# A change to a kernel

A Trainium2 kernel in Tile for eight cores. Each change is traced through the code before it is run; then its result is given, and at the end why.

## The inputs

From the reference program:

~~~python
kernel_name = 'mk_prb_d1_jaxref_r8_709e4a'
_drawn_inputs = setup_float32
def setup_float32(seed: int=0):
    np.random.seed(seed)
    _w = jnp.asarray
    def _L0_attn_setup():
        import jax, jax.numpy as jnp
        import numpy as np
        B, S, D = (4, 256, 256)
        H, HD = (16, 128)
        key = jax.random.key(0)
        ks = jax.random.split(key, 5)
        sd = 1.0 / np.sqrt(D)
        return {'hidden_states': jax.random.normal(ks[0], (B, S, D), dtype=jnp.float32), 'Wq': jax.random.uniform(ks[1], (D, H * HD), jnp.float32, -sd, sd), 'Wk': jax.random.uniform(ks[2], (D, H * HD), jnp.float32, -sd, sd), 'Wv': jax.random.uniform(ks[3], (D, H * HD), jnp.float32, -sd, sd), 'Wo': jax.random.uniform(ks[4], (H * HD, D), jnp.float32, -sd, sd)}
    _L0_attn_in = _L0_attn_setup()
    def _L0_ffn_setup():
        import jax, jax.numpy as jnp
        import numpy as np
        HID = 256
        INTER = 1024
        NEXP = 8
        TOPK = 2
        EPS = 1e-05
        def _mock_fused_moe(x, selected_experts, routing_weights, expert_weight):
            y = jnp.einsum('bsh,hd->bsd', x, expert_weight)
            scale = routing_weights.sum(axis=-1, keepdims=True)
            return y * scale
        key = jax.random.key(0)
        ks = jax.random.split(key, 6)
        s = lambda fan_in: 1.0 / np.sqrt(fan_in)
        return {'hidden_states': jax.random.normal(ks[0], (4, 512, HID), dtype=jnp.float32), 'gate_w': jax.random.uniform(ks[1], (HID, NEXP), jnp.float32, -s(HID), s(HID)), 'up_w': jax.random.uniform(ks[2], (HID, INTER), jnp.float32, -s(HID), s(HID)), 'down_w': jax.random.uniform(ks[3], (INTER, HID), jnp.float32, -s(INTER), s(INTER)), 'expert_weight': jax.random.normal(ks[4], (HID, HID), dtype=jnp.float32), 'ln_gamma': jnp.ones((HID,), jnp.float32), 'ln_beta': jnp.zeros((HID,), jnp.float32)}
    _L0_ffn_in = _L0_ffn_setup()
    _d = {'L0_attn_hidden_states': _L0_attn_in['hidden_states'], 'L0_attn_Wq': _L0_attn_in['Wq'], 'L0_attn_Wk': _L0_attn_in['Wk'], 'L0_attn_Wv': _L0_attn_in['Wv'], 'L0_attn_Wo': _L0_attn_in['Wo'], 'L0_ffn_gate_w': _L0_ffn_in['gate_w'], 'L0_ffn_up_w': _L0_ffn_in['up_w'], 'L0_ffn_down_w': _L0_ffn_in['down_w'], 'L0_ffn_expert_weight': _L0_ffn_in['expert_weight'], 'L0_ffn_ln_gamma': _L0_ffn_in['ln_gamma'], 'L0_ffn_ln_beta': _L0_ffn_in['ln_beta']}
    _x0 = _d['L0_attn_hidden_states']
    _d['L0_attn_hidden_states'] = jax.random.normal(jax.random.fold_in(jax.random.key(0), 1), (4, 1024, 256), dtype=_x0.dtype)
    del _x0
    return _d
def setup_float32(seed=0):
    import zlib
    import numpy as np
    out = dict(_drawn_inputs(seed))
    spreads = {'L0_ffn_ln_gamma': (1.0, 0.2), 'L0_ffn_ln_beta': (0.0, 0.1)}
    factors = {}
    for name, (base, spread) in spreads.items():
        noise = np.random.default_rng([zlib.crc32(name.encode()), seed]).standard_normal(out[name].shape)
        drawn = base * np.exp(spread * noise) if base else spread * noise
        out[name] = jnp.asarray(drawn.astype(out[name].dtype))
    for name, factor in factors.items():
        out[name] = (out[name] * factor).astype(out[name].dtype)
    return out
def setup_inputs():
    return {k: jnp.asarray(v).astype(jnp.bfloat16) for k, v in setup_float32(0).items()}
~~~

## The kernel

This version passes the check below.

~~~python
import concourse.bass as bass
from concourse import mybir
from concourse.libnrt import (
    PhysicalAddress,
    get_dma_mask_from_physical,
    logical_to_physical_core_id,
)
BF = mybir.dt.bfloat16
F32 = mybir.dt.float32
ACTF = mybir.ActivationFunctionType
ALU = mybir.AluOpType
POOL = mybir.EngineType.Pool
S = 1024
NT = 8
D = 256
NH = 8
HD = 128
CH = 512
SCALE = HD ** -0.5
EPS = 1e-5
ALL = [list(range(8))]
def input_shard_spec():
    return {
        "L0_attn_hidden_states": (("core_a", "core_b"), None, None),
        "L0_attn_Wq": (None, "hbm"),
        "L0_attn_Wk": (None, "hbm"),
        "L0_attn_Wv": (None, "hbm"),
        "L0_attn_Wo": ("hbm", None),
    }
def send_to_rank0(tc, cc, sem, recv, slot_ap, part):
    nc = tc.nc
    for arm in tc.SwitchCoreId([POOL]):
        lg, node = arm.logical, arm.node_id_4
        rank = lg % 8
        n128 = lg % 128
        target = logical_to_physical_core_id(n128 - rank, node & 1, trn_type="TRN2")
        pa = PhysicalAddress.from_phys(target)
        mask = get_dma_mask_from_physical(arm.pa.phys, target)
        cc.remote_dma(
            slot_ap(rank), part, remote_sem=sem, pid=pa.pnc,
            routing_id=arm.pa.rid, dma_engine_mask=mask,
        )
        if rank == 0:
            total = 0
            for r in range(8):
                src = logical_to_physical_core_id(n128 + r, node & 1, trn_type="TRN2")
                total += bin(get_dma_mask_from_physical(src, target)).count("1")
            cc.wait_inc(sem, total, acquire=[recv])
def kernel(tc, ins, outs):
    nc = tc.nc
    x = ins["L0_attn_hidden_states"]
    out = outs[0]
    wq, wk, wv, wo = (ins["L0_attn_W" + c] for c in "qkvo")
    from contextlib import ExitStack
    with ExitStack() as es:
        const = es.enter_context(tc.sbuf_pool(name="const", bufs=1))
        work = es.enter_context(tc.sbuf_pool(name="work", bufs=3))
        ps = es.enter_context(tc.psum_pool(name="ps", bufs=1))
        pid = nc.partition_id()
        half = pid % 2
        nc.scalar.preload_act_table_set("natural_log_exp_and_others")
        xt = const.tile([128, NT, D], BF, name="xt")
        for t in range(0, NT, 2):
            nc.sync.dma_start(out=xt[:, t:t + 2, :], in_=x[0, t * 128:(t + 2) * 128, :].rearrange("(t p) d -> p t d", p=128))
        wq_s = const.tile([128, 2, 1024], BF, name="wq_s")
        wk_s = const.tile([128, 2, 1024], BF, name="wk_s")
        wv_s = const.tile([128, 2, 1024], BF, name="wv_s")
        for w_s, w in ((wv_s, wv), (wq_s, wq), (wk_s, wk)):
            nc.scalar.dma_start(out=w_s[:], in_=w[:, :].rearrange("(k p) n -> p k n", p=128))
        up_s = const.tile([128, 2, 1024], BF, name="up_s")
        nc.sync.dma_start(out=up_s[:], in_=ins["L0_ffn_up_w"][:, :].rearrange("(k p) n -> p k n", p=128))
        eg_s = const.tile([128, 2, 264], BF, name="eg_s")
        nc.sync.dma_start(out=eg_s[:, :, 0:256], in_=ins["L0_ffn_expert_weight"][:, :].rearrange("(k p) n -> p k n", p=128))
        nc.sync.dma_start(out=eg_s[:, :, 256:264], in_=ins["L0_ffn_gate_w"][:, :].rearrange("(k p) n -> p k n", p=128))
        dn_s = const.tile([128, 8, 256], BF, name="dn_s")
        nc.sync.dma_start(out=dn_s[:], in_=ins["L0_ffn_down_w"][:, :].rearrange("(k p) n -> p k n", p=128))
        wo_s = const.tile([128, 8, 256], BF, name="wo_s")
        nc.sync.dma_start(out=wo_s[:], in_=wo[:, :].rearrange("(k p) n -> p k n", p=128))
        gam = const.tile([128, 256], BF, name="gam")
        bet = const.tile([128, 256], BF, name="bet")
        nc.scalar.dma_start(out=gam[:], in_=ins["L0_ffn_ln_gamma"][:].partition_broadcast(128))
        nc.scalar.dma_start(out=bet[:], in_=ins["L0_ffn_ln_beta"][:].partition_broadcast(128))
        xf = const.tile([128, 4, D], BF, name="xf")
        for c in range(2):
            nc.sync.dma_start(
                out=xf[:, 2 * c:2 * c + 2, :],
                in_=x[0, bass.ds(c * 512 + half * 256, 256), :].rearrange("(t p) d -> p t d", p=128),
            )
        ident = const.tile([128, 128], BF, name="ident")
        nc.gpsimd.memset(ident[:], 1.0)
        nc.gpsimd.affine_select(out=ident[:], in_=ident[:], pattern=[[1, 128]], compare_op=ALU.is_equal, fill=0.0, base=0, channel_multiplier=-1)
        vaug = const.tile([128, NT, NH, 130], BF, name="vaug")
        nc.gpsimd.memset(vaug[:, :, :, 128:130], 1.0)
        resf = const.tile([128, NT, 256], BF, name="resf")
        nc.gpsimd.memset(resf[:], 0.0)
        epst = const.tile([128, 1], F32, name="epst")
        nc.gpsimd.memset(epst[:], EPS)
        recv = [const.tile([128, 8, 4, 256], BF, name=f"recv{c}") for c in range(2)]
        for c in range(2):
            nc.gpsimd.memset(recv[c][:].bitcast(F32), 0.0)
        cc = es.enter_context(tc.collective(replica_groups=ALL, shared_outs=[recv[0][:], recv[1][:]], sems=2))
        xnT = const.tile([128, 2, S], BF, name="xnT")
        xfT = const.tile([128, 2, 512], BF, name="xfT")
        qT = const.tile([128, NH, S], BF, name="qT")
        kT = const.tile([128, NH, S], BF, name="kT")
        oT = const.tile([128, NH, S], BF, name="oT")
        hT = const.tile([128, 8, 512], BF, name="hT")
        def rstd_of(var_ap, n, tag):
            r = work.tile([128, n], F32, name=tag)
            nc.scalar.activation(out=r[:], in_=var_ap, func=ACTF.Ln, bias=epst[:])
            nc.scalar.activation(out=r[:], in_=r[:], func=ACTF.Exp, scale=-0.5)
            return r
        def layernorm(t0):
            n = 2
            mv = work.tile([128, n, 2], F32, name="mv")
            for i in range(n):
                st = work.tile([128, 6], F32, name="st")
                nc.vector.bn_stats(out=st[:], in_=xt[:, t0 + i, :])
                nc.vector.bn_aggr(out=mv[:, i, :], in_=st[:])
            r = rstd_of(mv[:, :, 1], n, "rs")
            pt = ps.tile([128, 2, 2, 128], BF, name="tp", tag="tp", bufs=1)
            for i in range(n):
                xn = work.tile([128, D], BF, name="xn")
                nc.vector.tensor_scalar(out=xn[:], in0=xt[:, t0 + i, :], scalar1=mv[:, i, 0:1], scalar2=r[:, i:i + 1], op0=ALU.subtract, op1=ALU.mult)
                for k in range(2):
                    nc.tensor.transpose(pt[:, k, i, :], xn[:, k * 128:(k + 1) * 128], ident[:])
            nc.vector.tensor_copy(out=xnT[:, :, t0 * 128:(t0 + 2) * 128], in_=pt[:].rearrange("p k i q -> p k (i q)"))
        def proj_qk(h, c):
            for w_s, dst in ((wq_s, qT), (wk_s, kT)):
                p = ps.tile([128, CH], F32, name="pj", tag="pj", bufs=2)
                for k in range(2):
                    nc.tensor.matmul(p[:], lhsT=w_s[:, k, h * 128:(h + 1) * 128], rhs=xnT[:, k, c * CH:(c + 1) * CH], start=k == 0, stop=k == 1)
                nc.vector.tensor_copy(out=dst[:, h, c * CH:(c + 1) * CH], in_=p[:])
        def proj_v(t, g):
            p = ps.tile([128, CH], F32, name="pj", tag="pj", bufs=2)
            for k in range(2):
                nc.tensor.matmul(p[:], lhsT=xnT[:, k, t * 128:(t + 1) * 128], rhs=wv_s[:, k, g * 512:(g + 1) * 512], start=k == 0, stop=k == 1)
            nc.scalar.copy(out=vaug[:, t, g * 4:(g + 1) * 4, 0:128], in_=p[:].rearrange("p (h d) -> p h d", h=4))
        def scores(h, c):
            blocks = {}
            groups = [[(j, 0)] for j in range(4 * c)]
            d = 4 * c
            groups += [[(d, 0)], [(d + 1, 1), (d + 3, 3)], [(d + 2, 2)]]
            for g in groups:
                sp = ps.tile([128, CH], F32, name="sp", tag="sp", bufs=3)
                pt = work.tile([128, CH], BF, name="pt", tag="pt", bufs=16)
                o = 0
                for (j, q0) in g:
                    w = CH - q0 * 128
                    nc.tensor.matmul(sp[:, o:o + w], lhsT=kT[:, h, j * 128:(j + 1) * 128], rhs=qT[:, h, c * CH + q0 * 128:(c + 1) * CH], start=True, stop=True)
                    for q in range(q0, 4):
                        blocks[j, q] = pt[:, o + (q - q0) * 128:o + (q - q0 + 1) * 128]
                    o += w
                nc.scalar.activation(out=pt[:, 0:o], in_=sp[:, 0:o], func=ACTF.Exp, scale=SCALE)
                for (j, q0) in g:
                    if j >= d:
                        b = blocks[j, q0]
                        nc.gpsimd.affine_select(out=b, in_=b, pattern=[[1, 128]], compare_op=ALU.is_ge, fill=0.0, base=0, channel_multiplier=-1)
            return blocks
        def pv(h, c, blocks):
            tp = ps.tile([128, CH], BF, name="tp", tag="tp", bufs=1)
            for qp in range(2):
                op = ps.tile([128, 2, 256], F32, name="op", tag="op", bufs=2)
                for i in range(2):
                    q = qp * 2 + i
                    js = list(range(4 * c + q + 1))
                    for j in js:
                        nc.tensor.matmul(op[:, i, 0:129], lhsT=blocks[j, q], rhs=vaug[:, j, h, 0:129], start=j == 0, stop=j == js[-1])
                rl = work.tile([128, 2], F32, name="rl")
                nc.vector.reciprocal(out=rl[:], in_=op[:, :, 128])
                ob = work.tile([128, 2, 128], BF, name="ob")
                nc.vector.tensor_tensor(out=ob[:], in0=op[:, :, 0:128], in1=rl[:].unsqueeze(2).broadcast_to([128, 2, 128]), op=ALU.mult)
                for i in range(2):
                    nc.tensor.transpose(tp[:, (qp * 2 + i) * 128:(qp * 2 + i + 1) * 128], ob[:, i, :], ident[:])
            nc.vector.tensor_copy(out=oT[:, h, c * CH:(c + 1) * CH], in_=tp[:])
        def ffn(c):
            cs = slice(c * 256, (c + 1) * 256)
            nc.vector.tensor_copy(out=xfT[:, :, cs], in_=xnT[:, :, bass.ds(c * 512 + half * 256, 256)])
            for m in range(8):
                p = ps.tile([128, 256], F32, name="pj", tag="pj", bufs=2)
                for k in range(2):
                    nc.tensor.matmul(p[:], lhsT=up_s[:, k, m * 128:(m + 1) * 128], rhs=xfT[:, k, cs], start=k == 0, stop=k == 1)
                r = work.tile([128, 256], BF, name="relu")
                nc.scalar.activation(out=r[:], in_=p[:], func=ACTF.Relu)
                nc.vector.tensor_tensor(out=hT[:, m, cs], in0=r[:], in1=r[:], op=ALU.mult)
            for t in (2 * c, 2 * c + 1):
                ts = slice(t * 128, (t + 1) * 128)
                pe_ = ps.tile([128, 264], F32, name="pj", tag="pj", bufs=2)
                for k in range(2):
                    nc.tensor.matmul(pe_[:], lhsT=xfT[:, k, ts], rhs=eg_s[:, k, :], start=k == 0, stop=k == 1)
                lg = work.tile([128, 8], F32, name="lg")
                nc.vector.tensor_copy(out=lg[:], in_=pe_[:, 256:264])
                top = work.tile([128, 8], F32, name="top")
                nc.vector.max(out=top[:], in_=lg[:])
                sc = work.tile([128, 1], F32, name="sc")
                nc.vector.tensor_tensor(out=sc[:], in0=top[:, 0:1], in1=top[:, 1:2], op=ALU.add)
                moe = work.tile([128, 256], F32, name="moe")
                nc.scalar.activation(out=moe[:], in_=pe_[:, 0:256], func=ACTF.Copy, scale=sc[:])
                pd = ps.tile([128, 256], F32, name="pj", tag="pj", bufs=2)
                for m in range(8):
                    nc.tensor.matmul(pd[:], lhsT=hT[:, m, ts], rhs=dn_s[:, m, :], start=m == 0, stop=m == 7)
                y = work.tile([128, 256], F32, name="y")
                nc.vector.tensor_tensor(out=y[:], in0=pd[:], in1=moe[:], op=ALU.add)
                st = work.tile([128, 6], F32, name="st2")
                mv = work.tile([128, 2], F32, name="mv2")
                nc.vector.bn_stats(out=st[:], in_=y[:])
                nc.vector.bn_aggr(out=mv[:], in_=st[:])
                r = rstd_of(mv[:, 1:2], 1, "rs2")
                nc.vector.tensor_scalar(out=y[:], in0=y[:], scalar1=mv[:, 0:1], scalar2=r[:], op0=ALU.subtract, op1=ALU.mult)
                nc.gpsimd.tensor_tensor(out=y[:], in0=y[:], in1=gam[:], op=ALU.mult)
                nc.gpsimd.tensor_tensor(out=y[:], in0=y[:], in1=bet[:], op=ALU.add)
                nc.vector.tensor_tensor(out=resf[:, bass.ds(c * 4 + half * 2 + (t - 2 * c), 1), :], in0=y[:].unsqueeze(1), in1=xf[:, t:t + 1, :], op=ALU.add)
        part = const.tile([128, NT, 256], BF, name="part")
        def wo_chunk(c):
            for t in range(4 * c, 4 * c + 4):
                p = ps.tile([128, 256], F32, name="pj", tag="pj", bufs=2)
                for h in range(NH):
                    nc.tensor.matmul(p[:], lhsT=oT[:, h, t * 128:(t + 1) * 128], rhs=wo_s[:, h, :], start=h == 0, stop=h == NH - 1)
                nc.vector.tensor_tensor(out=part[:, t, :], in0=p[:], in1=resf[:, t, :], op=ALU.add)
        def finish(c):
            send_to_rank0(tc, cc, cc.sems[c], recv[c][:], lambda r: recv[c][:, r, :, :], part[:, 4 * c:4 * c + 4, :])
            for b in range(4):
                o = work.tile([128, 4, 256], BF, name="fin", bufs=4)
                nc.vector.tensor_tensor(out=o[:], in0=recv[c][:, 2 * b, :, :], in1=recv[c][:, 2 * b + 1, :, :], op=ALU.add)
                nc.sync.dma_start(out=out[b, c * 512:(c + 1) * 512, :].rearrange("(t p) d -> p t d", p=128), in_=o[:])
        for c in range(2):
            layernorm(4 * c)
            layernorm(4 * c + 2)
            for t in range(4 * c, 4 * c + 4):
                for g in range(2):
                    proj_v(t, g)
            proj_qk(0, c)
            prev = None
            for h in range(NH):
                b = scores(h, c)
                if h + 1 < NH:
                    proj_qk(h + 1, c)
                if prev is not None:
                    pv(h - 1, c, prev)
                prev = b
            ffn(c)
            pv(NH - 1, c, prev)
            wo_chunk(c)
            finish(c)
~~~

## The check

Each version is built for the chip and then run in the instruction-level simulator with its race detector on. The run must end, and the outputs must be finite and agree with the reference within bounds. A version can fail by a data race, a semaphore race, a deadlock, NaN or inf, wrong values, a read of memory that it has not written, or a refusal by the build. The simulator fills memory that was never written with NaN and refuses most reads of bytes that still belong to an earlier tile. Tile gives a tile its slot at its first write; tiles of one tag take their slots in the order in which the code first writes them, while other ready work may be reordered; a deadlock over slots is found when the kernel is built.

## Change 1, to the kernel above

~~~diff
--- before.py
+++ after.py
@@ -1,3 +1,4 @@
+from contextlib import ExitStack
 import concourse.bass as bass
 from concourse import mybir
 from concourse.libnrt import (
@@ -10,6 +11,7 @@
 ACTF = mybir.ActivationFunctionType
 ALU = mybir.AluOpType
 POOL = mybir.EngineType.Pool
+PE = mybir.EngineType.PE
 S = 1024
 NT = 8
 D = 256
@@ -27,23 +29,24 @@
         "L0_attn_Wv": (None, "hbm"),
         "L0_attn_Wo": ("hbm", None),
     }
-def send_to_rank0(tc, cc, sem, recv, slot_ap, part):
-    nc = tc.nc
+def rank0_phys(arm):
+    lg, node = arm.logical, arm.node_id_4
+    return logical_to_physical_core_id(lg % 128 - lg % 8, node & 1, trn_type="TRN2")
+def send_to_rank0(tc, cc, sem, slot_ap, part):
     for arm in tc.SwitchCoreId([POOL]):
-        lg, node = arm.logical, arm.node_id_4
-        rank = lg % 8
-        n128 = lg % 128
-        target = logical_to_physical_core_id(n128 - rank, node & 1, trn_type="TRN2")
+        target = rank0_phys(arm)
         pa = PhysicalAddress.from_phys(target)
-        mask = get_dma_mask_from_physical(arm.pa.phys, target)
         cc.remote_dma(
-            slot_ap(rank), part, remote_sem=sem, pid=pa.pnc,
-            routing_id=arm.pa.rid, dma_engine_mask=mask,
+            slot_ap(arm.logical % 8), part, remote_sem=sem, pid=pa.pnc,
+            routing_id=arm.pa.rid, dma_engine_mask=get_dma_mask_from_physical(arm.pa.phys, target),
         )
-        if rank == 0:
+def wait_on_rank0(tc, cc, sem, recv):
+    for arm in tc.SwitchCoreId([POOL]):
+        if arm.logical % 8 == 0:
+            target = rank0_phys(arm)
             total = 0
             for r in range(8):
-                src = logical_to_physical_core_id(n128 + r, node & 1, trn_type="TRN2")
+                src = logical_to_physical_core_id(arm.logical % 128 + r, arm.node_id_4 & 1, trn_type="TRN2")
                 total += bin(get_dma_mask_from_physical(src, target)).count("1")
             cc.wait_inc(sem, total, acquire=[recv])
 def kernel(tc, ins, outs):
@@ -51,194 +54,288 @@
     x = ins["L0_attn_hidden_states"]
     out = outs[0]
     wq, wk, wv, wo = (ins["L0_attn_W" + c] for c in "qkvo")
-    from contextlib import ExitStack
     with ExitStack() as es:
         const = es.enter_context(tc.sbuf_pool(name="const", bufs=1))
         work = es.enter_context(tc.sbuf_pool(name="work", bufs=3))
         ps = es.enter_context(tc.psum_pool(name="ps", bufs=1))
+        nc.scalar.preload_act_table_set("natural_log_exp_and_others")
+        xt = const.tile([128, NT, D], BF, name="xt")
+        def load_x(t):
+            nc.sync.dma_start(out=xt[:, t:t + 2, :], in_=x[0, t * 128:(t + 2) * 128, :].rearrange("(t p) d -> p t d", p=128))
+        def weight(eng, name, w, parts=1):
+            t = const.tile([128, w.shape[0] // 128, w.shape[1]], BF, name=name)
+            n = w.shape[1] // parts
+            for i in range(parts):
+                eng.dma_start(out=t[:, :, i * n:(i + 1) * n], in_=w[:, i * n:(i + 1) * n].rearrange("(k p) n -> p k n", p=128))
+            return t
+        load_x(0)
+        load_x(2)
+        wv_s = weight(nc.scalar, "wv_s", wv, 2)
+        wq_s = weight(nc.sync, "wq_s", wq)
+        wk_s = weight(nc.scalar, "wk_s", wk)
+        load_x(4)
+        load_x(6)
         pid = nc.partition_id()
         half = pid % 2
-        nc.scalar.preload_act_table_set("natural_log_exp_and_others")
-        xt = const.tile([128, NT, D], BF, name="xt")
-        for t in range(0, NT, 2):
-            nc.sync.dma_start(out=xt[:, t:t + 2, :], in_=x[0, t * 128:(t + 2) * 128, :].rearrange("(t p) d -> p t d", p=128))
-        wq_s = const.tile([128, 2, 1024], BF, name="wq_s")
-        wk_s = const.tile([128, 2, 1024], BF, name="wk_s")
-        wv_s = const.tile([128, 2, 1024], BF, name="wv_s")
-        for w_s, w in ((wv_s, wv), (wq_s, wq), (wk_s, wk)):
-            nc.scalar.dma_start(out=w_s[:], in_=w[:, :].rearrange("(k p) n -> p k n", p=128))
-        up_s = const.tile([128, 2, 1024], BF, name="up_s")
-        nc.sync.dma_start(out=up_s[:], in_=ins["L0_ffn_up_w"][:, :].rearrange("(k p) n -> p k n", p=128))
+        epst = const.tile([128, 1], F32, name="epst")
+        nc.vector.memset(epst[:], EPS)
+        warm = const.tile([128, 512], BF, name="warm")
+        nc.vector.memset(warm[:], 0.0)
+        ident = const.tile([128, 128], BF, name="ident")
+        nc.gpsimd.memset(ident[:], 1.0)
+        nc.gpsimd.affine_select(out=ident[:], in_=ident[:], pattern=[[1, 128]], compare_op=ALU.is_equal, fill=0.0, base=0, channel_multiplier=-1)
+        vaug = const.tile([128, NT, NH, 130], BF, name="vaug")
+        nc.gpsimd.memset(vaug[:, :, :, 128:130], 1.0)
+        resf = const.tile([128, NT, 256], BF, name="resf")
+        nc.gpsimd.memset(resf[:].bitcast(F32), 0.0)
+        recv0 = const.tile([128, 8, 4, 256], BF, name="recv0")
+        recv1 = const.tile([128, 4, 8, 256], BF, name="recv1")
+        nc.gpsimd.memset(recv0[:].bitcast(F32), 0.0)
+        nc.gpsimd.memset(recv1[:].bitcast(F32), 0.0)
+        cc = es.enter_context(tc.collective(replica_groups=ALL, shared_outs=[recv0[:], recv1[:]], sems=5))
+        xnT = const.tile([128, 2, S], BF, name="xnT")
+        xfT = const.tile([128, 2, 512], BF, name="xfT")
+        qT = const.tile([128, NH, S], BF, name="qT")
+        kT = const.tile([128, NH, S], BF, name="kT")
+        oT = const.tile([128, NH, S], BF, name="oT")
+        hT = const.tile([128, 8, 512], BF, name="hT")
+        part = const.tile([128, NT, 256], BF, name="part")
+        def bank(tag, dt=F32, cols=512):
+            bufs = {"sp": 3, "op": 2, "pj": 2, "tp": 4}[tag]
+            return ps.tile([128, cols], dt, name=tag, tag=tag, bufs=bufs)
+        es.enter_context(tc.manual_schedule(engines={PE, POOL}))
+        w_ps = bank("sp")
+        for _ in range(6):
+            nc.tensor.matmul(w_ps[:], lhsT=warm[:, 0:128], rhs=warm[:], start=True, stop=True)
+        def rstd_of(var_ap, n, tag):
+            r = work.tile([128, n], F32, name=tag)
+            nc.scalar.activation(out=r[:], in_=var_ap, func=ACTF.Ln, bias=epst[:])
+            nc.scalar.activation(out=r[:], in_=r[:], func=ACTF.Exp, scale=-0.5)
+            return r
+        def layernorm(t0, n):
+            mv = work.tile([128, n, 2], F32, name=f"mv{n}")
+            for i in range(n):
+                st = work.tile([128, 6], F32, name="st")
+                nc.vector.bn_stats(out=st[:], in_=xt[:, t0 + i, :])
+                nc.vector.bn_aggr(out=mv[:, i, :], in_=st[:])
+            r = rstd_of(mv[:, :, 1], n, f"rs{n}")
+            xns = []
+            for i in range(n):
+                xn = work.tile([128, D], BF, name="xn", bufs=8)
+                nc.vector.tensor_scalar(out=xn[:], in0=xt[:, t0 + i, :], scalar1=mv[:, i, 0:1], scalar2=r[:, i:i + 1], op0=ALU.subtract, op1=ALU.mult)
+                xns.append(xn)
+            return xns
+        def ln_tr(t, xn):
+            pt = bank("tp", BF, 256)
+            for k in range(2):
+                nc.tensor.transpose(pt[:, k * 128:(k + 1) * 128], xn[:, k * 128:(k + 1) * 128], ident[:])
+            nc.vector.tensor_copy(out=xnT[:, :, t * 128:(t + 1) * 128], in_=pt[:].rearrange("p (k q) -> p k q", k=2))
+        def proj_qk(w_s, dst, h, c, eng):
+            p = bank("pj")
+            for k in range(2):
+                nc.tensor.matmul(p[:], lhsT=w_s[:, k, h * 128:(h + 1) * 128], rhs=xnT[:, k, c * CH:(c + 1) * CH], start=k == 0, stop=k == 1)
+            eng(out=dst[:, h, c * CH:(c + 1) * CH], in_=p[:])
+        def proj_v(t, g, eng=None):
+            p = bank("pj")
+            for k in range(2):
+                nc.tensor.matmul(p[:], lhsT=xnT[:, k, t * 128:(t + 1) * 128], rhs=wv_s[:, k, g * 512:(g + 1) * 512], start=k == 0, stop=k == 1)
+            (eng or nc.scalar.copy)(out=vaug[:, t, g * 4:(g + 1) * 4, 0:128], in_=p[:].rearrange("p (h d) -> p h d", h=4))
+        def score_groups(c):
+            d = 4 * c
+            return [[(j, 0)] for j in range(d)] + [[(d, 0)], [(d + 1, 1), (d + 3, 3)], [(d + 2, 2)]]
+        def scores(h, c, g, blocks):
+            sp = bank("sp")
+            pt = work.tile([128, CH], BF, name="pt", tag="pt", bufs=16)
+            o = 0
+            for (j, q0) in g:
+                w = CH - q0 * 128
+                nc.tensor.matmul(sp[:, o:o + w], lhsT=kT[:, h, j * 128:(j + 1) * 128], rhs=qT[:, h, c * CH + q0 * 128:(c + 1) * CH], start=True, stop=True)
+                for q in range(q0, 4):
+                    blocks[j, q] = pt[:, o + (q - q0) * 128:o + (q - q0 + 1) * 128]
+                o += w
+            nc.scalar.activation(out=pt[:, 0:o], in_=sp[:, 0:o], func=ACTF.Exp, scale=SCALE)
+            for (j, q0) in g:
+                if j >= 4 * c:
+                    b = blocks[j, q0]
+                    nc.gpsimd.affine_select(out=b, in_=b, pattern=[[1, 128]], compare_op=ALU.is_ge, fill=0.0, base=0, channel_multiplier=-1)
+        opt = {}
+        def pv(h, c, q, blocks):
+            if q % 2 == 0:
+                opt[h, c] = bank("op")
+            op = opt[h, c][:].rearrange("p (i n) -> p i n", i=2)
+            for j in range(4 * c + q + 1):
+                nc.tensor.matmul(op[:, q % 2, 0:129], lhsT=blocks[j, q], rhs=vaug[:, j, h, 0:129], start=j == 0, stop=j == 4 * c + q)
+            if q % 2 == 0:
+                return
+            rl = work.tile([128, 2], F32, name="rl")
+            nc.vector.reciprocal(out=rl[:], in_=op[:, :, 128])
+            ob = work.tile([128, 2, 128], BF, name="ob", bufs=4)
+            nc.vector.tensor_tensor(out=ob[:], in0=op[:, :, 0:128], in1=rl[:].unsqueeze(2).broadcast_to([128, 2, 128]), op=ALU.mult)
+            def tr():
+                tp = bank("tp", BF, 256)
+                for i in range(2):
+                    nc.tensor.transpose(tp[:, i * 128:(i + 1) * 128], ob[:, i, :], ident[:])
+                q0 = (4 * c + q - 1) * 128
+                nc.vector.tensor_copy(out=oT[:, h, q0:q0 + 256], in_=tp[:])
+            late.append([2, tr])
+        def ffn_in(c):
+            nc.vector.tensor_copy(out=xfT[:, :, c * 256:(c + 1) * 256], in_=xnT[:, :, bass.ds(c * 512 + half * 256, 256)])
+        def ffn_up(c, m0):
+            cs = slice(c * 256, (c + 1) * 256)
+            p = bank("pj")
+            for i in range(2):
+                m = m0 + i
+                for k in range(2):
+                    nc.tensor.matmul(p[:, i * 256:(i + 1) * 256], lhsT=up_s[:, k, m * 128:(m + 1) * 128], rhs=xfT[:, k, cs], start=k == 0, stop=k == 1)
+            r = work.tile([128, 512], BF, name="relu")
+            nc.scalar.activation(out=r[:], in_=p[:], func=ACTF.Relu)
+            r3 = r[:].rearrange("p (i n) -> p i n", i=2)
+            nc.vector.tensor_tensor(out=hT[:, m0:m0 + 2, cs], in0=r3, in1=r3, op=ALU.mult)
+        moes = {}
+        def ffn_moe(t):
+            p = bank("pj")
+            for k in range(2):
+                nc.tensor.matmul(p[:, 0:264], lhsT=xfT[:, k, t * 128:(t + 1) * 128], rhs=eg_s[:, k, :], start=k == 0, stop=k == 1)
+            top = work.tile([128, 8], F32, name="top")
+            nc.vector.max(out=top[:], in_=p[:, 256:264])
+            sc = work.tile([128, 1], F32, name="sc")
+            nc.vector.tensor_tensor(out=sc[:], in0=top[:, 0:1], in1=top[:, 1:2], op=ALU.add)
+            moes[t] = work.tile([128, 256], F32, name="moe", bufs=4)
+            nc.scalar.activation(out=moes[t][:], in_=p[:, 0:256], func=ACTF.Copy, scale=sc[:])
+        def ffn_down(t):
+            p = bank("pj")
+            for m in range(8):
+                nc.tensor.matmul(p[:, 0:256], lhsT=hT[:, m, t * 128:(t + 1) * 128], rhs=dn_s[:, m, :], start=m == 0, stop=m == 7)
+            y = work.tile([128, 256], F32, name="y")
+            nc.vector.tensor_tensor(out=y[:], in0=p[:, 0:256], in1=moes[t][:], op=ALU.add)
+            st = work.tile([128, 6], F32, name="st2")
+            mv = work.tile([128, 2], F32, name="mv2")
+            nc.vector.bn_stats(out=st[:], in_=y[:])
+            nc.vector.bn_aggr(out=mv[:], in_=st[:])
+            r = rstd_of(mv[:, 1:2], 1, "rs1")
+            nc.vector.tensor_scalar(out=y[:], in0=y[:], scalar1=mv[:, 0:1], scalar2=r[:], op0=ALU.subtract, op1=ALU.mult)
+            nc.gpsimd.tensor_tensor(out=y[:], in0=y[:], in1=gam[:], op=ALU.mult)
+            nc.gpsimd.tensor_tensor(out=y[:], in0=y[:], in1=bet[:], op=ALU.add)
+            nc.vector.tensor_tensor(out=resf[:, bass.ds((t // 2) * 4 + half * 2 + t % 2, 1), :], in0=y[:].unsqueeze(1), in1=xf[:, t:t + 1, :], op=ALU.add)
+        wop = {}
+        def wo_tile(t, hs, tag="pj"):
+            if 0 in hs:
+                wop[t] = bank(tag)
+            for h in hs:
+                nc.tensor.matmul(wop[t][:, 0:256], lhsT=oT[:, h, t * 128:(t + 1) * 128], rhs=wo_s[:, h, :], start=h == 0, stop=h == NH - 1)
+            if NH - 1 in hs:
+                nc.vector.tensor_tensor(out=part[:, t, :], in0=wop[t][:, 0:256], in1=resf[:, t, :], op=ALU.add)
+        def out_tiles(t0, n, eng):
+            for t in range(t0, t0 + n):
+                o = work.tile([128, 4, 256], BF, name="fin", bufs=4)
+                r = recv0[:, :, t, :] if t < 4 else recv1[:, t - 4, :, :]
+                r = r.rearrange("p (b s) d -> p b s d", s=2)
+                eng.tensor_tensor(out=o[:], in0=r[:, :, 0, :], in1=r[:, :, 1, :], op=ALU.add)
+                nc.sync.dma_start(out=out[:, t * 128:(t + 1) * 128, :].rearrange("b p d -> p b d"), in_=o[:])
+        late = []
+        def run(atom):
+            atom()
+            for e in late:
+                e[0] -= 1
+            while late and late[0][0] < 0:
+                late.pop(0)[1]()
+        def flush():
+            while late:
+                late.pop(0)[1]()
+        def mix(ss, os):
+            done = 0
+            for i, s in enumerate(ss):
+                run(s)
+                upto = (i + 1) * len(os) // len(ss)
+                for o in os[done:upto]:
+                    run(o)
+                done = upto
+        vcopy, acopy = nc.vector.tensor_copy, nc.scalar.copy
+        P = lambda f, *a: (lambda: f(*a))
+        xn = layernorm(0, 2)
+        ln_tr(0, xn[0])
+        ln_tr(1, xn[1])
+        xn += layernorm(2, 2)
+        proj_v(0, 0)
+        proj_v(0, 1)
+        ln_tr(2, xn[2])
+        proj_v(1, 0)
+        proj_v(1, 1)
+        ln_tr(3, xn[3])
         eg_s = const.tile([128, 2, 264], BF, name="eg_s")
         nc.sync.dma_start(out=eg_s[:, :, 0:256], in_=ins["L0_ffn_expert_weight"][:, :].rearrange("(k p) n -> p k n", p=128))
         nc.sync.dma_start(out=eg_s[:, :, 256:264], in_=ins["L0_ffn_gate_w"][:, :].rearrange("(k p) n -> p k n", p=128))
-        dn_s = const.tile([128, 8, 256], BF, name="dn_s")
-        nc.sync.dma_start(out=dn_s[:], in_=ins["L0_ffn_down_w"][:, :].rearrange("(k p) n -> p k n", p=128))
-        wo_s = const.tile([128, 8, 256], BF, name="wo_s")
-        nc.sync.dma_start(out=wo_s[:], in_=wo[:, :].rearrange("(k p) n -> p k n", p=128))
+        up_s = weight(nc.sync, "up_s", ins["L0_ffn_up_w"])
+        dn_s = weight(nc.sync, "dn_s", ins["L0_ffn_down_w"])
         gam = const.tile([128, 256], BF, name="gam")
         bet = const.tile([128, 256], BF, name="bet")
-        nc.scalar.dma_start(out=gam[:], in_=ins["L0_ffn_ln_gamma"][:].partition_broadcast(128))
-        nc.scalar.dma_start(out=bet[:], in_=ins["L0_ffn_ln_beta"][:].partition_broadcast(128))
+        nc.sync.dma_start(out=gam[:], in_=ins["L0_ffn_ln_gamma"][:].partition_broadcast(128))
+        nc.sync.dma_start(out=bet[:], in_=ins["L0_ffn_ln_beta"][:].partition_broadcast(128))
+        wo_s = weight(nc.sync, "wo_s", wo)
         xf = const.tile([128, 4, D], BF, name="xf")
         for c in range(2):
             nc.sync.dma_start(
                 out=xf[:, 2 * c:2 * c + 2, :],
                 in_=x[0, bass.ds(c * 512 + half * 256, 256), :].rearrange("(t p) d -> p t d", p=128),
             )
-        ident = const.tile([128, 128], BF, name="ident")
-        nc.gpsimd.memset(ident[:], 1.0)
-        nc.gpsimd.affine_select(out=ident[:], in_=ident[:], pattern=[[1, 128]], compare_op=ALU.is_equal, fill=0.0, base=0, channel_multiplier=-1)
-        vaug = const.tile([128, NT, NH, 130], BF, name="vaug")
-        nc.gpsimd.memset(vaug[:, :, :, 128:130], 1.0)
-        resf = const.tile([128, NT, 256], BF, name="resf")
-        nc.gpsimd.memset(resf[:], 0.0)
-        epst = const.tile([128, 1], F32, name="epst")
-        nc.gpsimd.memset(epst[:], EPS)
-        recv = [const.tile([128, 8, 4, 256], BF, name=f"recv{c}") for c in range(2)]
-        for c in range(2):
-            nc.gpsimd.memset(recv[c][:].bitcast(F32), 0.0)
-        cc = es.enter_context(tc.collective(replica_groups=ALL, shared_outs=[recv[0][:], recv[1][:]], sems=2))
-        xnT = const.tile([128, 2, S], BF, name="xnT")
-        xfT = const.tile([128, 2, 512], BF, name="xfT")
-        qT = const.tile([128, NH, S], BF, name="qT")
-        kT = const.tile([128, NH, S], BF, name="kT")
-        oT = const.tile([128, NH, S], BF, name="oT")
-        hT = const.tile([128, 8, 512], BF, name="hT")
-        def rstd_of(var_ap, n, tag):
-            r = work.tile([128, n], F32, name=tag)
-            nc.scalar.activation(out=r[:], in_=var_ap, func=ACTF.Ln, bias=epst[:])
-            nc.scalar.activation(out=r[:], in_=r[:], func=ACTF.Exp, scale=-0.5)
-            return r
-        def layernorm(t0):
-            n = 2
-            mv = work.tile([128, n, 2], F32, name="mv")
-            for i in range(n):
-                st = work.tile([128, 6], F32, name="st")
-                nc.vector.bn_stats(out=st[:], in_=xt[:, t0 + i, :])
-                nc.vector.bn_aggr(out=mv[:, i, :], in_=st[:])
-            r = rstd_of(mv[:, :, 1], n, "rs")
-            pt = ps.tile([128, 2, 2, 128], BF, name="tp", tag="tp", bufs=1)
-            for i in range(n):
-                xn = work.tile([128, D], BF, name="xn")
-                nc.vector.tensor_scalar(out=xn[:], in0=xt[:, t0 + i, :], scalar1=mv[:, i, 0:1], scalar2=r[:, i:i + 1], op0=ALU.subtract, op1=ALU.mult)
-                for k in range(2):
-                    nc.tensor.transpose(pt[:, k, i, :], xn[:, k * 128:(k + 1) * 128], ident[:])
-            nc.vector.tensor_copy(out=xnT[:, :, t0 * 128:(t0 + 2) * 128], in_=pt[:].rearrange("p k i q -> p k (i q)"))
-        def proj_qk(h, c):
-            for w_s, dst in ((wq_s, qT), (wk_s, kT)):
-                p = ps.tile([128, CH], F32, name="pj", tag="pj", bufs=2)
-                for k in range(2):
-                    nc.tensor.matmul(p[:], lhsT=w_s[:, k, h * 128:(h + 1) * 128], rhs=xnT[:, k, c * CH:(c + 1) * CH], start=k == 0, stop=k == 1)
-                nc.vector.tensor_copy(out=dst[:, h, c * CH:(c + 1) * CH], in_=p[:])
-        def proj_v(t, g):
-            p = ps.tile([128, CH], F32, name="pj", tag="pj", bufs=2)
-            for k in range(2):
-                nc.tensor.matmul(p[:], lhsT=xnT[:, k, t * 128:(t + 1) * 128], rhs=wv_s[:, k, g * 512:(g + 1) * 512], start=k == 0, stop=k == 1)
-            nc.scalar.copy(out=vaug[:, t, g * 4:(g + 1) * 4, 0:128], in_=p[:].rearrange("p (h d) -> p h d", h=4))
-        def scores(h, c):
+        proj_v(2, 0)
+        proj_v(2, 1)
+        proj_qk(wq_s, qT, 0, 0, vcopy)
+        proj_qk(wk_s, kT, 0, 0, acopy)
+        xn += layernorm(4, 4)
+        proj_v(3, 0)
+        proj_v(3, 1)
+        prev = None
+        fill = [P(ln_tr, 4, xn[4]), P(ln_tr, 5, xn[5]), P(ln_tr, 6, xn[6]), P(ln_tr, 7, xn[7])]
+        ffn_in(0)
+        f2 = [P(ffn_up, 0, 0), P(ffn_up, 0, 2), P(ffn_up, 0, 4), P(ffn_up, 0, 6), P(ffn_moe, 0), P(ffn_moe, 1), P(ffn_down, 0), P(ffn_down, 1)]
+        f3 = [P(proj_v, t, g) for t in range(4, 8) for g in range(2)]
+        fill += [a for ab in zip(f3, f2) for a in ab]
+        per = -(-len(fill) // NH)
+        for h in range(NH):
             blocks = {}
-            groups = [[(j, 0)] for j in range(4 * c)]
-            d = 4 * c
-            groups += [[(d, 0)], [(d + 1, 1), (d + 3, 3)], [(d + 2, 2)]]
-            for g in groups:
-                sp = ps.tile([128, CH], F32, name="sp", tag="sp", bufs=3)
-                pt = work.tile([128, CH], BF, name="pt", tag="pt", bufs=16)
-                o = 0
-                for (j, q0) in g:
-                    w = CH - q0 * 128
-                    nc.tensor.matmul(sp[:, o:o + w], lhsT=kT[:, h, j * 128:(j + 1) * 128], rhs=qT[:, h, c * CH + q0 * 128:(c + 1) * CH], start=True, stop=True)
-                    for q in range(q0, 4):
-                        blocks[j, q] = pt[:, o + (q - q0) * 128:o + (q - q0 + 1) * 128]
-                    o += w
-                nc.scalar.activation(out=pt[:, 0:o], in_=sp[:, 0:o], func=ACTF.Exp, scale=SCALE)
-                for (j, q0) in g:
-                    if j >= d:
-                        b = blocks[j, q0]
-                        nc.gpsimd.affine_select(out=b, in_=b, pattern=[[1, 128]], compare_op=ALU.is_ge, fill=0.0, base=0, channel_multiplier=-1)
-            return blocks
-        def pv(h, c, blocks):
-            tp = ps.tile([128, CH], BF, name="tp", tag="tp", bufs=1)
-            for qp in range(2):
-                op = ps.tile([128, 2, 256], F32, name="op", tag="op", bufs=2)
-                for i in range(2):
-                    q = qp * 2 + i
-                    js = list(range(4 * c + q + 1))
-                    for j in js:
-                        nc.tensor.matmul(op[:, i, 0:129], lhsT=blocks[j, q], rhs=vaug[:, j, h, 0:129], start=j == 0, stop=j == js[-1])
-                rl = work.tile([128, 2], F32, name="rl")
-                nc.vector.reciprocal(out=rl[:], in_=op[:, :, 128])
-                ob = work.tile([128, 2, 128], BF, name="ob")
-                nc.vector.tensor_tensor(out=ob[:], in0=op[:, :, 0:128], in1=rl[:].unsqueeze(2).broadcast_to([128, 2, 128]), op=ALU.mult)
-                for i in range(2):
-                    nc.tensor.transpose(tp[:, (qp * 2 + i) * 128:(qp * 2 + i + 1) * 128], ob[:, i, :], ident[:])
-            nc.vector.tensor_copy(out=oT[:, h, c * CH:(c + 1) * CH], in_=tp[:])
-        def ffn(c):
-            cs = slice(c * 256, (c + 1) * 256)
-            nc.vector.tensor_copy(out=xfT[:, :, cs], in_=xnT[:, :, bass.ds(c * 512 + half * 256, 256)])
-            for m in range(8):
-                p = ps.tile([128, 256], F32, name="pj", tag="pj", bufs=2)
-                for k in range(2):
-                    nc.tensor.matmul(p[:], lhsT=up_s[:, k, m * 128:(m + 1) * 128], rhs=xfT[:, k, cs], start=k == 0, stop=k == 1)
-                r = work.tile([128, 256], BF, name="relu")
-                nc.scalar.activation(out=r[:], in_=p[:], func=ACTF.Relu)
-                nc.vector.tensor_tensor(out=hT[:, m, cs], in0=r[:], in1=r[:], op=ALU.mult)
-            for t in (2 * c, 2 * c + 1):
-                ts = slice(t * 128, (t + 1) * 128)
-                pe_ = ps.tile([128, 264], F32, name="pj", tag="pj", bufs=2)
-                for k in range(2):
-                    nc.tensor.matmul(pe_[:], lhsT=xfT[:, k, ts], rhs=eg_s[:, k, :], start=k == 0, stop=k == 1)
-                lg = work.tile([128, 8], F32, name="lg")
-                nc.vector.tensor_copy(out=lg[:], in_=pe_[:, 256:264])
-                top = work.tile([128, 8], F32, name="top")
-                nc.vector.max(out=top[:], in_=lg[:])
-                sc = work.tile([128, 1], F32, name="sc")
-                nc.vector.tensor_tensor(out=sc[:], in0=top[:, 0:1], in1=top[:, 1:2], op=ALU.add)
-                moe = work.tile([128, 256], F32, name="moe")
-                nc.scalar.activation(out=moe[:], in_=pe_[:, 0:256], func=ACTF.Copy, scale=sc[:])
-                pd = ps.tile([128, 256], F32, name="pj", tag="pj", bufs=2)
-                for m in range(8):
-                    nc.tensor.matmul(pd[:], lhsT=hT[:, m, ts], rhs=dn_s[:, m, :], start=m == 0, stop=m == 7)
-                y = work.tile([128, 256], F32, name="y")
-                nc.vector.tensor_tensor(out=y[:], in0=pd[:], in1=moe[:], op=ALU.add)
-                st = work.tile([128, 6], F32, name="st2")
-                mv = work.tile([128, 2], F32, name="mv2")
-                nc.vector.bn_stats(out=st[:], in_=y[:])
-                nc.vector.bn_aggr(out=mv[:], in_=st[:])
-                r = rstd_of(mv[:, 1:2], 1, "rs2")
-                nc.vector.tensor_scalar(out=y[:], in0=y[:], scalar1=mv[:, 0:1], scalar2=r[:], op0=ALU.subtract, op1=ALU.mult)
-                nc.gpsimd.tensor_tensor(out=y[:], in0=y[:], in1=gam[:], op=ALU.mult)
-                nc.gpsimd.tensor_tensor(out=y[:], in0=y[:], in1=bet[:], op=ALU.add)
-                nc.vector.tensor_tensor(out=resf[:, bass.ds(c * 4 + half * 2 + (t - 2 * c), 1), :], in0=y[:].unsqueeze(1), in1=xf[:, t:t + 1, :], op=ALU.add)
-        part = const.tile([128, NT, 256], BF, name="part")
-        def wo_chunk(c):
-            for t in range(4 * c, 4 * c + 4):
-                p = ps.tile([128, 256], F32, name="pj", tag="pj", bufs=2)
-                for h in range(NH):
-                    nc.tensor.matmul(p[:], lhsT=oT[:, h, t * 128:(t + 1) * 128], rhs=wo_s[:, h, :], start=h == 0, stop=h == NH - 1)
-                nc.vector.tensor_tensor(out=part[:, t, :], in0=p[:], in1=resf[:, t, :], op=ALU.add)
-        def finish(c):
-            send_to_rank0(tc, cc, cc.sems[c], recv[c][:], lambda r: recv[c][:, r, :, :], part[:, 4 * c:4 * c + 4, :])
-            for b in range(4):
-                o = work.tile([128, 4, 256], BF, name="fin", bufs=4)
-                nc.vector.tensor_tensor(out=o[:], in0=recv[c][:, 2 * b, :, :], in1=recv[c][:, 2 * b + 1, :, :], op=ALU.add)
-                nc.sync.dma_start(out=out[b, c * 512:(c + 1) * 512, :].rearrange("(t p) d -> p t d", p=128), in_=o[:])
-        for c in range(2):
-            layernorm(4 * c)
-            layernorm(4 * c + 2)
-            for t in range(4 * c, 4 * c + 4):
-                for g in range(2):
-                    proj_v(t, g)
-            proj_qk(0, c)
-            prev = None
-            for h in range(NH):
-                b = scores(h, c)
-                if h + 1 < NH:
-                    proj_qk(h + 1, c)
-                if prev is not None:
-                    pv(h - 1, c, prev)
-                prev = b
-            ffn(c)
-            pv(NH - 1, c, prev)
-            wo_chunk(c)
-            finish(c)
+            ss = [P(scores, h, 0, g, blocks) for g in score_groups(0)]
+            nh, ncn = (h + 1, 0) if h + 1 < NH else (0, 1)
+            os = [P(proj_qk, wq_s, qT, nh, ncn, vcopy), P(proj_qk, wk_s, kT, nh, ncn, acopy)]
+            os += fill[h * per:(h + 1) * per]
+            if prev is not None:
+                os += [P(pv, h - 1, 0, q, prev) for q in range(4)]
+            mix(ss, os)
+            prev = blocks
+        ffn_in(1)
+        fills = {
+            2: [P(wo_tile, t, range(NH)) for t in range(0, 2)],
+            3: [P(wo_tile, t, range(NH)) for t in range(2, 4)] + [lambda: send_to_rank0(tc, cc, cc.sems[0], lambda r: recv0[:, r, :, :], part[:, 0:4, :])],
+            4: [P(ffn_up, 1, 0), P(ffn_up, 1, 2)],
+            5: [P(ffn_up, 1, 4), P(ffn_up, 1, 6)],
+            6: [P(ffn_moe, 2), P(ffn_moe, 3), P(ffn_down, 2), P(ffn_down, 3)],
+            7: [lambda: wait_on_rank0(tc, cc, cc.sems[0], recv0[:]), lambda: out_tiles(0, 4, nc.gpsimd)],
+        }
+        pc = (NH - 1, 0)
+        for h in range(NH):
+            blocks = {}
+            ss = [P(scores, h, 1, g, blocks) for g in score_groups(1)]
+            os = []
+            if h + 1 < NH:
+                os += [P(proj_qk, wq_s, qT, h + 1, 1, vcopy), P(proj_qk, wk_s, kT, h + 1, 1, vcopy)]
+            os += fills.get(h, [])
+            os += [P(pv, pc[0], pc[1], q, prev) for q in range(4)]
+            mix(ss, os)
+            prev, pc = blocks, (h, 1)
+        L = range(NH - 1)
+        run(P(wo_tile, 4, L, "pj"))
+        pv(NH - 1, 1, 0, prev)
+        pv(NH - 1, 1, 1, prev)
+        run(P(wo_tile, 5, L, "pj"))
+        pv(NH - 1, 1, 2, prev)
+        pv(NH - 1, 1, 3, prev)
+        run(P(wo_tile, 6, L, "sp"))
+        run(P(wo_tile, 7, L, "sp"))
+        flush()
+        for t in range(4, 8):
+            wo_tile(t, [NH - 1])
+        for t in range(4, 8):
+            send_to_rank0(tc, cc, cc.sems[t - 3], lambda r: recv1[:, t - 4, r, :], part[:, t, :])
+        for t in range(4, 8):
+            wait_on_rank0(tc, cc, cc.sems[t - 3], recv1[:, t - 4, :, :])
+            out_tiles(t, 1, nc.vector)
~~~

### Trace

**1. The diff in order.**
- Imports: `ExitStack` moves to the top, and `PE` is added.
- `send_to_rank0` is split: the send stays, and the wait becomes `wait_on_rank0`, with its own `SwitchCoreId`.
- Loads move into `load_x` and `weight`. `epst` is set on Vector, `warm` is new, and `resf` is cleared as F32.
- `recv1` becomes `[128, 4, 8, 256]`, and `sems` goes from 2 to 5.
- `bank()` serves PSUM: sp 3, op 2, pj 2, tp 4 slots, with tp 256 columns of BF.
- `manual_schedule` covers PE and POOL.
- Layernorm, projections, scores, PV, FFN and Wo become atoms; `mix`, `run`, `late` and `flush` order them.
- The tail sends tiles 4 to 7 one at a time.

**2. PSUM space.** An sp, op or pj tile is 512 × 4 = 2048 B, one bank. That makes 3 + 2 + 2 = 7 banks, or 14336 B. A tp tile is 256 × 2 = 512 B, and four are 2048 B, for 16384 B in all: exactly the 16 KiB partition. If each tp slot were rounded to a bank, the total would be 11 banks, or 22528 B, and the build would refuse it. The kernel prints no allocator line. Four quarter-bank slots filling the one remaining bank point to packing by bytes, but this stays the largest doubt here.

**3. If four tp slots share a bank, is there a conflict?** PE writes one slot while Vector may copy another. The Trainium skill's PSUM page says that engines on one bank and quadrant collide even at disjoint columns, so these need an order. Tile tracks PSUM dependencies by bank and adds that order only within one tile, and each tp slot holds a tile of its own. These BF transposes never accumulate, so clearing the bank's bits harms no neighbour.

**4. SBUF.** Const: xt 4096, wq/wk/wv 12288, up 4096, eg 1056, dn and wo 8192, gam and bet 1024, xf 2048, ident 256, vaug 16640, resf 4096, recv 32768, xnT 4096, xfT 2048, q/k/oT 49152, hT 8192, part 4096, warm 1024, epst 32: 155200 B. Work: pt 16384, xn 4096, fin 8192, relu 3072, ob 2048, moe 4096, y 3072, about 41 KiB with the small tiles. The total is near 192 KiB of about 208.

**5. Names and tags.** Layernorm's `name=f"mv{n}"` gives "mv2" for n=2, and `ffn_down` also uses "mv2". Do they clash? Shapes `[128,2,2]` and `[128,2]` share three slots sized to the larger. Both early layernorms finish reading theirs well before `ffn_down(0)`, so sharing costs only a slot wait. "rs1", "rs2" and "rs4" are distinct. `weight` passes a distinct `name` each time. `eg_s`, `up_s`, `gam` and `xf` are bound before any atom that uses them runs.

**6. Startup.** `xn` takes 2 + 2 + 4 = 8 tiles with `bufs=8`. `proj_v(0,·)` follows `ln_tr(0)`, and `proj_qk(...,0,0,...)` follows `ln_tr(3)`. `w_ps` is written from `warm`, which has its memset, and is never read; its slot frees after the sixth matmul.

**7. Chunk 0 fillers.** `fill` has 4 + 16 = 20 atoms, and `per` is 3. Head 0 runs `ln_tr` 4 to 6. Head 1 runs `ln_tr` 7, `proj_v(4,0)`, `ffn_up(0,0)`. Head 6 gets items 18 and 19, `proj_v(7,1)` and `ffn_down(1)`. Head 7 has only the `proj_qk` pair for chunk 1 and PV of head 6. Thus xnT columns 512 to 1023 are complete before head 7 reads them, and every V tile exists before chunk 1. The FFN order is four ups, two moe, two down, so hT is whole before `ffn_down`.

**8. `mix` and pt slots.** For chunk 1, `ss` has 7 groups, and `upto` reaches `len(os)` on the last trip. The previous 7 pt tiles plus the current 7 make 14, under 16. All four PV atoms of the previous head finish before a third set begins. At the chunk boundary it is 3 + 7.

**9. Accumulation groups.** In `pv`, q even completes columns 0:129 before q odd starts at column 256 of the same bank. The second `start` clears bits but not data, and the first group adds nothing afterwards. `ffn_up` does the same with two 256-column halves. The second scores group is 384 + 128 = 512. Wo groups held open have a bank of their own.

**10. Late transposes.** `late.append([2, tr])` is decremented at once by the same `run` to 1, then 0, then -1 two atoms later. PV of head 6, q=3, is the last atom of the last mix, leaving its entry at 1. `run(wo_tile 4)` makes it 0; that atom reads oT tile 4, whose transpose came from q=1 and was issued after q=3. `run(wo_tile 5)` reads tile 5, also done, then pops the entry. `wo_tile` 6 and 7 read heads 0 to 6 after that. Head 7 is left to `flush()`, which precedes `wo_tile(t, [NH - 1])`.

**11. Slot deadlock under fixed PE order.** The tail holds pj twice (tiles 4, 5) and sp twice (6, 7). Between them only op and tp are taken, so nothing asks for a third pj. PV's two op tiles are freed by the Vector multiply. ob has 4 slots and at most two are pending. POOL's `y` operations depend only on PE work earlier in code order. Every slot release precedes its reuse in that order.

**12. Wo of chunk 0.** Head 7 of chunk 0 gets its PV in chunk 1's head 0, and its last transpose is popped during head 1. Wo tiles run at heads 2 and 3, after resf is filled.

**13. Exchange.** Send 0 is issued at head 3, and the wait at head 7, on POOL. On each semaphore every rank sends before the wait, so no cycle forms. `cc.sems[t - 3]` uses 1 to 4, one semaphore per transfer, so increments of different sends cannot mix. The lambda over `t` is called inside the same iteration. `acquire` names the slice that `out_tiles` reads next: `recv1[:, t - 4, :, :]`. Both memsets precede the collective's entry. The internals of `cc` and `manual_schedule` are not printed.

**14. Operands.** `nc.vector.max` reads PSUM F32, with one PSUM input. The POOL `out_tiles` reads recv0 and writes fin, all in SBUF, and no added POOL operation touches PSUM. `out_tiles` sums rank pairs 2b and 2b+1 as before, and the store's rearrangement matches `[128,4,256]`.

**15. Weighing.** Values, groups, slots and semaphores close. What remains is tp's granularity from step 2, where a whole-bank rounding would be a certain refusal. The exact 16384 B fit favours packing. The riskiest new access is Vector's read of recv1 slices while later slices still arrive, closed by `cc.wait_inc(sem, total, acquire=[recv])` on a semaphore of its own. The forecast is a pass, with refusal as the alternative.

Verdict before the run: it passes the check (chance of passing: 60 in 100).

### Result

The version was refused by the build.

~~~text
ValueError: Not enough space for pool "ps" with 22 kb per partition, max_allocated=0 in MemoryType.PSUM. There was 8 banks left
Pool allocated at kernel.py:76
~~~

## Trying a fix

Step 2 of the trace named this fault as its alternative: every slot takes a bank, so 3 + 2 + 2 + 4 slots of 2 KiB are the message's "22 kb", against "8 banks left". `"tp": 4` set it off; the repair must return three banks.

~~~diff
--- before.py
+++ after.py
@@ -102,5 +102,5 @@
         part = const.tile([128, NT, 256], BF, name="part")
         def bank(tag, dt=F32, cols=512):
-            bufs = {"sp": 3, "op": 2, "pj": 2, "tp": 4}[tag]
+            bufs = {"sp": 3, "op": 2, "pj": 2, "tp": 1}[tag]
             return ps.tile([128, cols], dt, name=tag, tag=tag, bufs=bufs)
         es.enter_context(tc.manual_schedule(engines={PE, POOL}))
~~~

The pool now asks for 3 + 2 + 2 + 1 = 8 banks, the same split as before the change. Each `tp` tile is filled by two transposes and copied out before the next is written, so one slot cannot hold PE in a cycle; the open Wo groups sit in `pj` and `sp`. The refusal came early, so `manual_schedule` over the Switch arms and the split send and wait remain untested and could hide a second fault. Chance of passing: 73 in 100.

The patched version passed the check.

The run confirms that the bank count was the only fault that the check finds. It does not show what one slot costs, and the patched version was not run on a chip. The patch cures the fault for the check. It gives up the four-slot rotation, so each pair of transposes waits for the previous copy out of `tp`. Another split that sums to eight, such as two `tp` and two `sp` slots, is untried.

## Why change 1 failed

The deciding rule is that Tile pads each PSUM tile to whole banks, so a tile of 512 B costs as much as one of 2048 B; the Trainium skill's PSUM page supplies the eight banks of 2 KiB per partition. Before the change the transposes' tag had `bufs=1`, and the four tags filled PSUM exactly.

On a chip. The build refuses this version, so no program exists and nothing reaches a chip.

The trace in hindsight. Step 2 went wrong. It worked out the right total, "11 banks, or 22528 B, and the build would refuse it", and then set it aside because "Four quarter-bank slots filling the one remaining bank point to packing by bytes". A neat fit was taken as evidence of how the allocator counts. The printed `bufs` of the kernel before the change already fill PSUM. Step 3 rests on the same sharing, which this version never has, since its tp slots are whole banks. Step 15 repeated the argument as "The exact 16384 B fit favours packing".

Step 8 is loose as well: "All four PV atoms of the previous head finish before a third set begins" concerns issue order, and the slot count of 14 under 16 stands. Step 10 misplaces two transposes. In the last mix six `os` atoms alternate with the scores, so the q=1 entry of head 6 is popped by the run of the q=2 atom, before q=3. Head 7's q=1 entry is popped by the run of `wo_tile` 7, and only its q=3 entry is left to `flush()`. The order still holds, since both come before their reads of oT.

Step 13 puts the wait itself on POOL, but `cc.wait_inc` as called here only declares the count and holds no engine; what waits is this core's later access of the acquired buffer, here the `nc.gpsimd` adds of `out_tiles`. The patched version keeps the send, the wait, the late transposes and the open Wo groups unchanged, and its pass bears out their outcome, with one tp slot in place of four.

To carry over. When a change raises a PSUM tag's `bufs` or adds a tag, count slots in whole 2 KiB banks whatever a tile's byte size, and compare the sum over all tags with eight.
